# A change to a kernel

A Trainium2 kernel in raw Bass. Each change is traced through the code before it is run; then its result is given, and at the end why.

## The inputs

From the reference program:

~~~python
kernel_name = 'mk_adj_ffn_d1_adj_r2_2a3826'
~~~

The reference program's inputs, by name, type and shape:

~~~text
x: float32 [64, 128, 128]
adj: int32 [64, 128, 128]
L0_gnn_W_msg: float32 [128, 128]
L0_gnn_W_upd: float32 [128, 128]
L0_gnn_bias: float32 [128]
L0_ffn_Wr: float32 [128, 8]
L0_ffn_br: float32 [8]
L0_ffn_ln_g: float32 [8, 128]
L0_ffn_ln_b: float32 [8, 128]
L0_ffn_W1: float32 [8, 128, 512]
L0_ffn_b1: float32 [8, 512]
L0_ffn_W2: float32 [8, 512, 128]
L0_ffn_b2: float32 [8, 128]
~~~

## The kernel

This version passes the check below. Parts that the changes do not touch are left out, as marked.

~~~python
import numpy as np
import concourse.bass as bass
from concourse import mybir
from contextlib import ExitStack
F32, F16, BF16, I32 = mybir.dt.float32, mybir.dt.float16, mybir.dt.bfloat16, mybir.dt.int32
ALU = mybir.AluOpType
ACT = mybir.ActivationFunctionType
AX = mybir.AxisListType
P = 128
B, N, D = 64, 128, 128
E, H = 8, 512
C = H // P
TOKENS = B * N
EPS = 1e-5
G = 8
HG = G // 2
STEPS = B // G
PAIRS = [(a, b) for a in range(E) for b in range(a + 1, E)]
NP = len(PAIRS)
SEG = TOKENS + P
PAD_SEG = NP * SEG
TILES = TOKENS // P + NP - 1
RING = 8
MU, RS, WA, WB, TOK, ROW = D, D + 1, D + 2, D + 3, D + 4, D + 8
BIG = -3.0e38
class Done:
    def __init__(self, engine, sem):
        self.engine, self.sem, self.base, self.n = engine, sem, 0, 0
    def __call__(self, instruction):
        instruction.then_inc(self.sem, 1)
        self.n += 1
        return self.base + self.n
    def wait(self, mark):
        self.engine.wait_ge(self.sem, mark)
    def rebase(self, base):
        self.base, self.n = base, 0
def moe_gnn(nc, x, adj, W_msg, W_upd, bias, Wr, br, ln_g, ln_b, W1, b1, W2, b2, out):
    ctx = ExitStack()
    with ctx:
        def sb(name, shape, dt):
            return ctx.enter_context(nc.sbuf_tensor(name, shape, dt))
        def sem(name):
            return ctx.enter_context(nc.semaphore(name))
        rows = nc.dram_tensor("rows", (PAD_SEG + P, ROW), F32, kind="Internal").ap()
# ... lines 45 to 56 left out
        padrow = sb("padrow", [P, ROW], F32)
        wr = sb("wr", [P, E], F32)
        brb = sb("brb", [P, E], F32)
        wgnn = sb("wgnn", [P, 2 * D], F32)
        bias_rows = sb("bias_rows", [3, 2, D], F32)
        bias_rest = sb("bias_rest", [3, 2, D], F32)
        bias_part = sb("bias_part", [3, 3, 2, D], BF16)
        bias3 = sb("bias3", [3, 2, D], BF16)
        sel3 = sb("sel3", [3, 3], F32)
        w1f = sb("w1f", [P, E, H], F32)
        w2f = sb("w2f", [P, E, C, D], F32)
        w1h = [sb(f"w1h{c}", [P, E, P], F16) for c in range(C)]
        w1l = [sb(f"w1l{c}", [P, E, P], F16) for c in range(C)]
        w2h = [sb(f"w2h{c}", [P, E, D], F16) for c in range(C)]
        w2l = [sb(f"w2l{c}", [P, E, D], F16) for c in range(C)]
        b1c = [sb(f"b1c{c}", [P, E], F32) for c in range(C)]
        small_rows = sb("small_rows", [2 * E + E * C, P], F32)
        small_cols = sb("small_cols", [P, 2 * E + E * C], F32)
        b2row = sb("b2row", [2, E, D], F32)
        b2s = sb("b2s", [E, D], F32)
        b2sc = sb("b2sc", [2, E, D], F32)
        b2hi = sb("b2hi", [2, E, D], F16)
        b2t = sb("b2t", [P, E, D], F16)
        b2hi32 = sb("b2hi32", [2, E, D], F32)
        halfsel = sb("halfsel", [2, 1], F32)
        ones2 = sb("ones2", [P, P], F16)
        b1s = sb("b1s", [P, C, E], F32)
        gsc = sb("gsc", [P, E], F32)
        amax = sb("amax", [P, 4], F32)
        amax_all = sb("amax_all", [P, 4], F32)
        amw = sb("amw", [P, E], F32)
        sc = sb("sc", [P, 16], F32)
        X = sb("X", [P, 3, G, D], F32)
        ADJ = sb("ADJ", [P, 2, G, N], I32)
        AF = sb("AF", [P, 2, G, N], F32)
        XN = sb("XN", [P, 2, G, D], F32)
        XNT = sb("XNT", [P, 2, HG * P], F32)
        UH = sb("UH", [P, G, 2 * D + 1], F32)
        T = sb("T", [P, 2, HG, D], F32)
        SR = sb("SR", [P, 4, G, ROW], F32)
        XT = sb("XT", [P, G, D], F32)
        XTT = sb("XTT", [P, 2, HG * P], F32)
        st1 = sb("st1", [P, G, 6], F32)
        mv1 = sb("mv1", [P, G, 2], F32)
        ve1 = sb("ve1", [P, G], F32)
        nm1 = sb("nm1", [P, 2, G], F32)
        r1 = sb("r1", [P, G], F32)
        st2 = sb("st2", [P, G, 6], F32)
        mv2 = sb("mv2", [P, G, 2], F32)
        nm2 = sb("nm2", [P, 2, G], F32)
        ve2 = sb("ve2", [P, 2, G], F32)
        r2 = sb("r2", [P, 2, G], F32)
        dg = sb("dg", [P, 4, G], F32)
        L = sb("L", [P, 4, G, E], F32)
        rt = sb("rt", [P, 20, G], F32)
        oh = sb("oh", [P, G, NP], BF16)
        carry = sb("carry", [P, NP], BF16)
        csum = sb("csum", [P, NP], BF16)
# ... lines 115 to 126 left out
        R = sb("R", [P, RING, ROW], F32)
# ... lines 128 to 135 left out
        bank = [ctx.enter_context(nc.psum_tensor(f"bank{i}", [P, 512], F32)) for i in range(8)]
        consts = sem("consts")
        gnn_w = sem("gnn_w")
        ffn_w = sem("ffn_w")
        w1_in, w2_in = sem("w1_in"), sem("w2_in")
        x_in = [sem(f"x_in{i}") for i in range(3)]
        adj_in = [sem(f"adj_in{i}") for i in range(2)]
        dve = sem("dve_done")
        setup_pe = sem("setup_pe")
        cols_ready, scales_ready = sem("cols_ready"), sem("scales_ready")
        w1_scaled, high_ready = sem("w1_scaled"), sem("high_ready")
        amax_in = sem("amax_in")
# ... lines 148 to 162 left out
        tab_ready, fill_ready, padded = sem("tab_ready"), sem("fill_ready"), sem("padded")
        weights_ready = sem("weights_ready")
        r_in = [sem(f"r_in{i}") for i in range(RING)]
        xs_ready, xtb_done, xh_ready, xl_ready = sem("xs_ready"), sem("xtb_done"), sem("xh_ready"), sem("xl_ready")
# ... lines 167 to 171 left out
        N_GNN_W = 8
        N_FFN_W = 3
        def wait_alone(eng, semaphore, value):
            eng.wait_ge(semaphore, value)
            eng.sem_inc(passed, 1)
        def live(j, lag, n):
            return not isinstance(j, int) or 0 <= j - lag < n
        def late(j, k):
            return not isinstance(j, int) or j - k >= 0
        def stage_a(step):
            for j in range(-2, STEPS + 2):
                step(j)
        def group(n):
            return 0 <= n < STEPS
        UH_BANK = (2, 0, 1, 2)
        def messages_of(g):
            return bank[3 + g // 3][:, g % 3 * (D + 1):(g % 3 + 1) * (D + 1)]
        B_FIRST = RING
        B_LAST = B_FIRST + (TILES - 3 - B_FIRST) // RING * RING
        def near(t, th, q, k):
            return t + k, th + (q + k) // RING, (q + k) % RING
        B_BLOCK = RING // 2
        B_SURE = TOKENS // P // RING * RING
        BLOCKS = list(range(B_SURE, B_LAST + 1, B_BLOCK))
        def needed(eng, t):
            used = nc.values_load(tiles_used[0:1, 0:1], engines=[eng.engine], min_val=0, max_val=TILES,
                                  skip_runtime_bounds_check_because="TILES is the most tiles that there can be")
            return eng.If(used > t - 3)
# ... lines 200 to 219 left out
        def pad_tails(eng, first, last):
            eng.wait_ge(fill_ready, 1)
            for p in range(first, last, 4):
                ends = nc.values_load_multi_w_load_instructions(
                    fill[0:1, p:p + 4], engines=[eng.engine], min_val=0, max_val=PAD_SEG - P,
                    skip_runtime_bounds_check_because="a segment holds all tokens and a tile more")[1]
                for at in ends:
                    eng.dma_start(rows[bass.ds(at, P), :], padrow[:, :]).then_inc(padded, 16)
        def load_experts(eng, t, n):
            return nc.values_load_multi_w_load_instructions(
                experts[0:1, bass.ds(t, 1), 0:n].rearrange("o t f -> o (t f)"), engines=[eng.engine], min_val=0,
                max_val=E - 1, skip_runtime_bounds_check_because="an expert's index times 0 or 1")[1]
        @block.sync
        def _(sp):
# ... lines 234 to 249 left out
            def load_rows(t, th, q):
                at = nc.values_load(tile_row[0:1, bass.ds(t, 1)], engines=[sp.engine], min_val=0, max_val=PAD_SEG,
                                    skip_runtime_bounds_check_because="a segment's row or that of the padding")
                if late(t, RING):
                    wait_alone(sp, stored[q], 16 * th)
                sp.dma_start(R[:, q], rows[bass.ds(at, P), :]).then_inc(r_in[q], 16)
            def step(t, th, q):
                if live(t, -3, TILES):
                    load_rows(*near(t, th, q, 3))
# ... lines 259 to 261 left out
            def all_stored(tiles):
                for q in range(min(RING, tiles)):
                    sp.wait_ge(stored[q], 16 * len(range(q, tiles, RING)))
# ... lines 265 to 269 left out
        def _(pool):
            n = [0]
            def const(instruction):
                instruction.then_inc(consts, 1)
                n[0] += 1
            def settle():
                pool.wait_ge(consts, n[0])
            const(pool.memset(ident[:], 0.0))
            const(pool.memset(nhalf[:], -0.5))
            const(pool.iota(tcol[:], pattern=[[0, 1]], base=0, channel_multiplier=1,
                            allow_small_or_imprecise_dtypes=True))
            const(pool.memset(ones_b[:], 1.0))
            const(pool.memset(UH[:, :, 2 * D:], 1.0))
# ... lines 283 to 286 left out
            def deviations(n):
                pool.wait_ge(ve1_ready, 2 * (n + 1))
                if n >= 1:
                    pool.wait_ge(xn_ready, G * n)
                pool.tensor_tensor(r1[:], ve1[:], nhalf[:, 0:G], ALU.pow).then_inc(r1_ready, 1)
                pool.wait_ge(r1_ready, 2 * n + 1)
                pool.tensor_tensor(nm1[:, 1], nm1[:, 0], r1[:], ALU.mult).then_inc(r1_ready, 1)
# ... lines 294 to 299 left out
            const(pool.memset(ones2[:], 0.0))
            const(pool.memset(amax[:], 0.0))
            settle()
            const(pool.affine_select(out=tri[:], in_=tri[:], compare_op=ALU.is_ge, fill=0.0, base=-1,
                                     pattern=[[1, P]], channel_multiplier=-1))
            const(pool.iota(rev[:], pattern=[[0, G], [-1, E]], base=E, channel_multiplier=0,
                            allow_small_or_imprecise_dtypes=True))
            off = 0
            for a in range(E - 1):
                k = E - 1 - a
                const(pool.iota(keys[:, :, off:off + k], pattern=[[0, G], [-1, k]],
                                base=E * (E - a) + E - (a + 1), channel_multiplier=0,
                                allow_small_or_imprecise_dtypes=True))
                const(pool.iota(exp_a[:, off:off + k], pattern=[[0, k]], base=a, channel_multiplier=0,
                                allow_small_or_imprecise_dtypes=True))
                const(pool.iota(exp_b[:, off:off + k], pattern=[[1, k]], base=a + 1, channel_multiplier=0,
                                allow_small_or_imprecise_dtypes=True))
                off += k
            const(pool.iota(rowb[:], pattern=[[0, G], [SEG, NP]], base=0, channel_multiplier=0,
                            allow_small_or_imprecise_dtypes=True))
            const(pool.iota(halfsel[:], pattern=[[0, 1]], base=0, channel_multiplier=1,
                            allow_small_or_imprecise_dtypes=True))
            const(pool.iota(tok[:], pattern=[[P, G]], base=0, channel_multiplier=1,
                            allow_small_or_imprecise_dtypes=True))
            const(pool.iota(padrow[:, TOK:TOK + 1].bitcast(I32), pattern=[[0, 1]], base=TOKENS,
                            channel_multiplier=0))
            assert n[0] == N_CONSTS, n[0]
            def scatter(n, graphs):
                if graphs[0] == 0:
                    pool.wait_ge(pos_ready, n + 1)
                for g in graphs:
                    pool.indirect_dma_start(rows[:, :], bass.IndirectOffsetOnAxis(ap=pos[:, n % 2, g:g + 1], axis=0),
                                            SR[:, n % 4, g, :], None).then_inc(scattered[n % 4], 16)
            def step(j):
# ... lines 334 to 348 left out
                if j == 0:
                    pool.wait_ge(amax_in, 1)
                    pool.partition_all_reduce(amax_all[:], amax[:], P, RMAX).then_inc(amax_out, 1)
            stage_a(step)
            def normal(t, th, q):
                wait_alone(pool, r_in[q], 16 * (th + 1))
                if late(t, 2):
                    wait_alone(pool, xtb_done, t - 1)
                pool.tensor_scalar(xs[:, q % 2], R[:, q, 0:D], R[:, q, MU:MU + 1], R[:, q, RS:RS + 1], ALU.subtract,
                                   ALU.mult).then_inc(xs_ready, 1)
            def store(t, th, q):
                wait_alone(pool, o_ready, t + 1)
                pool.indirect_dma_start(
                    out[:, :], bass.IndirectOffsetOnAxis(ap=R[:, q, TOK:TOK + 1].bitcast(I32), axis=0),
                    o[:, q, :], None, bounds_check=TOKENS - 1, oob_is_err=False).then_inc(stored[q], 16)
            def tile(t, th, q):
                if isinstance(t, int) and t == 0:
                    for s in range(3):
                        normal(s, 0, s)
                if live(t, -3, TILES):
                    normal(*near(t, th, q, 3))
                if live(t, 2, TILES):
                    store(*near(t, th, q, -2))
            stage_b(pool, tile, TILES + 2)
        @block.scalar
        def _(act):
            act.dma_start(wgnn[:, 0:D], W_upd).then_inc(gnn_w, 16)
            act.dma_start(wgnn[:, D:], W_msg).then_inc(gnn_w, 16)
            act.dma_start(b2s[:], b2).then_inc(gnn_w, 16)
            for g in range(2):
                act.dma_start(bias_rows[:, g, :], bias.rearrange("(o d) -> o d", o=1).partition_broadcast(3))\
                    .then_inc(gnn_w, 16)
            act.dma_start(wr[:], Wr).then_inc(gnn_w, 16)
            act.dma_start(brb[:], br.rearrange("(o e) -> o e", o=1).partition_broadcast(P)).then_inc(gnn_w, 16)
            act.dma_start(b2row[:], b2.rearrange("(o e) d -> o e d", o=1).partition_broadcast(2)).then_inc(gnn_w, 16)
            act.wait_ge(consts, N_EARLY)
            nc.scalar.activation(warm[:], nhalf[:, 0:1], ACT.Exp)
            act.dma_start(small_rows[0:E, :], ln_g).then_inc(ffn_w, 16)
            act.dma_start(small_rows[E:2 * E, :], ln_b).then_inc(ffn_w, 16)
            act.dma_start(small_rows[2 * E:, :], b1.rearrange("e (c p) -> (e c) p", p=P)).then_inc(ffn_w, 16)
            act.dma_start(w1f[:], W1.rearrange("e d h -> d e h")).then_inc(w1_in, 16)
            for e in range(2):
                act.dma_start(w2f[:, e * 4:(e + 1) * 4], W2[e * 4:(e + 1) * 4].rearrange("e (c p) d -> p e c d", p=P))\
                    .then_inc(w2_in, 16)
            def step(j):
                m = j + 1
                if group(m):
                    for h in range(2):
                        act.wait_ge(xnt_done, 2 * m + h + 1)
                        nc.scalar.activation(XNT[:, h], bank[h][:], ACT.Copy).then_inc(xnt_ready, 1)
                for k in range(2 * (j - 1), min(2 * j, E + 2 * C)) if j >= 1 else ():
                    c = k % C
                    if k == 0:
                        act.wait_ge(scales_ready, 1)
                    if k < E:
                        nc.scalar.activation(w1f[:, k], w1f[:, k], ACT.Copy, scale=gsc[:, k:k + 1])\
                            .then_inc(w1_scaled, 1)
                    elif k < E + C:
                        nc.scalar.activation(w2h[c][:], w2f[:, :, c], ACT.Copy, scale=sc[:, 4:5])\
                            .then_inc(high_ready, 1)
                    else:
                        act.wait_ge(w1_scaled, E)
                        nc.scalar.activation(w1h[c][:], w1f[:, :, c * P:(c + 1) * P], ACT.Copy).then_inc(high_ready, 1)
                if group(m):
                    for k in range(4):
                        act.wait_ge(uh_done, 4 * m + k + 1)
                        if m >= 1:
                            act.wait_ge(msg_used, G * m)
                        nc.scalar.activation(UH[:, 2 * k:2 * k + 2, 0:2 * D],
                                             bank[UH_BANK[k]][:].rearrange("p (g d) -> p g d", g=2), ACT.Copy)\
                            .then_inc(uh_ready, 1)
                if group(j + 2):
                    n = j + 2
                    act.wait_ge(adj_in[n % 2], 16 * (n // 2 + 1))
                    if n >= 2:
                        act.wait_ge(msg_done, 3 * (n - 1))
                    nc.scalar.activation(AF[:, n % 2], ADJ[:, n % 2], ACT.Copy).then_inc(adj_f32, 1)
                if group(j):
                    act.wait_ge(r2_ready, 3 * j + 2)
                    if j >= 1:
                        act.wait_ge(xt_done, 2 * j)
                    for g in range(G):
                        nc.scalar.activation(XT[:, g], SR[:, j % 4, g, 0:D], ACT.Identity, bias=nm2[:, 1, g:g + 1],
# ... lines 432 to 434 left out
                    nc.scalar.activation(rt[:, 7], rt[:, 6], ACT.Exp).then_inc(ex_ready, 1)
                if group(j):
                    for h in range(2):
                        act.wait_ge(xt_done, 2 * j + h + 1)
                        nc.scalar.activation(XTT[:, h], bank[h][:], ACT.Copy).then_inc(xtt_ready, 1)
                if group(j + 2):
                    act.wait_ge(r1_ready, 2 * (n + 1))
                    if n >= 2:
                        act.wait_ge(xnt_done, 2 * (n - 1))
                    for g in range(G):
                        nc.scalar.activation(XN[:, n % 2, g], X[:, n % 3, g], ACT.Identity, bias=nm1[:, 1, g:g + 1],
                                             scale=r1[:, g:g + 1]).then_inc(xn_ready, 1)
            stage_a(step)
            nc.scalar.activation(warm[:], nhalf[:, 0:1], ACT.Gelu)
            pad_tails(act, NP // 2 // 4 * 4, NP)
            def tile(t, th, q):
                def high(t, q):
                    act.wait_ge(xtb_done, t + 1)
                    nc.scalar.activation(xh[:, q], bank[6 + q % 2][:, 0:P], ACT.Copy).then_inc(xh_ready, 1)
                def gelu(t, q, k, ex):
                    u = 2 * t + k
                    z = 2 * (q % 2) + k
                    wait_alone(act, z_done, u + 1)
                    for c in range(C):
                        nc.scalar.activation(gl[:, z, c * P:(c + 1) * P], bank[z][:, c * P:(c + 1) * P], ACT.Gelu,
                                             bias=b1c[c][:, bass.ds(ex, 1)], scale=sc[:, 2:3])\
                            .then_inc(g_ready, 1)
                if isinstance(t, int) and t == 0:
                    act.wait_ge(weights_ready, 1 + 2 * C)
                    act.wait_ge(tab_ready, 8)
                    high(0, 0)
                if live(t, -1, TILES):
                    high(t + 1, (q + 1) % RING)
                if live(t, 0, TILES):
                    ex = load_experts(act, t, 2)
                    for c in range(C):
                        for k in range(2):
                            act.lower_ap(b1c[c][:, bass.ds(ex[k], 1)])
                    gelu(t, q, 0, ex[0])
                if live(t, 0, TILES):
                    gelu(t, q, 1, ex[1])
            stage_b(act, tile, TILES)
        @block.tensor
        def _(pe):
            mm = nc.tensor.matmul
            pe.wait_ge(consts, N_EARLY)
            def small_columns():
                ns = 2 * E + E * C
                pe.wait_ge(ffn_w, 16 * N_FFN_W)
                nc.tensor.transpose(bank[7][:, 0:ns], small_rows[:, :], ident[0:ns, 0:ns]).then_inc(setup_pe, 1)
            def beta_products():
                pe.wait_ge(cols_ready, 1)
                pe.wait_ge(w1_in, 16)
                for e in range(E):
                    for c in range(C):
                        mm(bank[7][:, c * E + e:c * E + e + 1], w1f[:, e, c * P:(c + 1) * P],
                           small_cols[:, E + e:E + e + 1], start=True, stop=True).then_inc(setup_pe, 1)
            def messages(m):
                if m >= 1:
                    pe.wait_ge(uh_ready, 4 * m)
                for h in range(2):
                    pe.wait_ge(xn_ready, G * m + HG * (h + 1))
                    for g in range(HG):
                        last = nc.tensor.transpose(bank[h][:, g * P:(g + 1) * P], XN[:, m % 2, h * HG + g, :], ident[:])
                    last.then_inc(xnt_done, 1)
                if m == 0:
                    pe.wait_ge(gnn_w, 16 * N_GNN_W)
                    pe.wait_ge(bias_ready, 1)
                for k in range(4):
                    pe.wait_ge(xnt_ready, 2 * m + k // 2 + 1)
                    if k == 3:
                        pe.wait_ge(uh_ready, 4 * m + 1)
                    to = bank[UH_BANK[k]]
                    for g in range(2):
                        at = (2 * k + g) % HG * P
                        mm(to[:, g * 2 * D:(g + 1) * 2 * D], XNT[:, k // 2, at:at + P], wgnn[:], start=(g == 0),
                           stop=False)
                    mm(to[:].rearrange("p (g d) -> p g d", g=2)[:, :, 0:D], ones_b[0:3, :], bias3[:], start=False,
                       stop=True).then_inc(uh_done, 1)
                pe.wait_ge(adj_f32, m + 1)
                if m >= 1:
                    pe.wait_ge(msg_used, G * m)
                for g in range(G):
                    pe.wait_ge(uh_ready, 4 * m + g // 2 + 1)
                    last = mm(messages_of(g), AF[:, m % 2, g, :], UH[:, g, D:], start=True, stop=True)
                    if g % 3 == 2 or g == G - 1:
                        last.then_inc(msg_done, 1)
            def logits(j):
# ... lines 523 to 531 left out
                for h in range(2):
# ... lines 533 to 535 left out
                    for g in range(HG):
                        gg = h * HG + g
                        last = mm(bank[6][:, gg * E:(gg + 1) * E], XTT[:, h, g * P:(g + 1) * P], wr[:],
                                  start=True, stop=True)
                    last.then_inc(lg_done, 1)
            def ranks(n):
                pe.wait_ge(oh_ready, n + 1)
                if n >= 1:
                    pe.wait_ge(pos_ready, n)
                mm(bank[7][:, 0:G * NP], tri[:], oh[:].rearrange("p g n -> p (g n)"), start=True, stop=False)
                for k in range(1, G):
                    mm(bank[7][:, k * NP:G * NP], ones_b[:], oh[:, 0:G - k].rearrange("p g n -> p (g n)"),
                       start=False, stop=False)
                mm(bank[7][:, 0:G * NP].rearrange("p (g n) -> p g n", g=G), ones_b[:],
                   carry[:].unsqueeze(1).to_broadcast([P, G, NP]), start=False, stop=True).then_inc(rank_done, 1)
            def totals():
                pe.wait_ge(oh_ready, STEPS)
                pe.wait_ge(lg_used, STEPS)
                for g in range(G):
                    mm(bank[6][:, 0:NP], ones_b[:], oh[:, g], start=(g == 0), stop=False)
                mm(bank[6][:, 0:NP], ones_b[:], carry[:], start=False, stop=True).then_inc(total_done, 1)
            def step(j):
                if j == STEPS + 1:
                    totals()
                if group(j - 2):
                    ranks(j - 2)
                if group(j - 1):
                    logits(j - 1)
                if group(j + 1):
                    messages(j + 1)
                if j == -1:
                    small_columns()
                if j == 0:
                    beta_products()
            stage_a(step)
            pe.wait_ge(fld_ready, 1)
            for f in range(3):
                mm(bank[5][0:1, f * P:(f + 1) * P], fld[:, f:f + 1], ident[:], start=True, stop=True)\
                    .then_inc(fld_row, 1)
            pe.wait_ge(weights_ready, 1 + 2 * C)
            pe.wait_ge(tab_ready, 8)
            def turn(t, q):
                pe.wait_ge(xs_ready, t + 1)
                nc.tensor.transpose(bank[6 + q % 2][:, 0:P], xs[:, q % 2, :], ident[:]).then_inc(xtb_done, 1)
            def up(t, q, k, ex):
                z = 2 * (q % 2) + k
                if k == 0:
                    pe.wait_ge(xl_ready, t + 1)
                for c in range(C):
                    zz = bank[z][:, c * P:(c + 1) * P]
                    wh = w1h[c][:, bass.ds(ex, 1), :]
                    mm(zz, wh, xh[:, q], start=True, stop=False)
                    mm(zz, wh, xl[:, q], start=False, stop=False)
                    last = mm(zz, w1l[c][:, bass.ds(ex, 1), :], xh[:, q], start=False, stop=True)
                last.then_inc(z_done, 1)
            def down(t, q, k, ex):
                u, z = 2 * t + k, 2 * (q % 2) + k
                pe.wait_ge(h_ready, 2 * (u + 1))
                y = bank[4 + q % 2][:, k * D:(k + 1) * D]
                mm(y, ones2[:], b2t[:, bass.ds(ex, 1), :], start=True, stop=False)
                for c in range(C):
                    mm(y, hh[:, z, c * P:(c + 1) * P], w2h[c][:, bass.ds(ex, 1), :], start=False, stop=False)
                    mm(y, hh[:, z, c * P:(c + 1) * P], w2l[c][:, bass.ds(ex, 1), :], start=False, stop=False)
                    last = mm(y, hl[:, z, c * P:(c + 1) * P], w2h[c][:, bass.ds(ex, 1), :], start=False,
                              stop=(c == C - 1))
                last.then_inc(y_done, 1)
            def addresses_up(ex):
                for c in range(C):
                    for w in (w1h, w1l):
                        pe.lower_ap(w[c][:, bass.ds(ex, 1), :], for_matmul_weights=True)
            def addresses_down(ex):
                pe.lower_ap(b2t[:, bass.ds(ex, 1), :])
                for c in range(C):
                    for w in (w2h, w2l):
                        pe.lower_ap(w[c][:, bass.ds(ex, 1), :])
# ... lines 611 to 631 left out
        def _(v):
            ts, tt, stt = nc.vector.tensor_scalar, nc.vector.tensor_tensor, nc.vector.scalar_tensor_tensor
            done = Done(v, dve)
            def bias_parts():
                v.wait_ge(consts, N_EARLY)
                for k in range(3):
                    done(ts(sel3[:, k:k + 1], tcol[0:3, :], float(k), None, ALU.is_equal))
                v.wait_ge(gnn_w, 16 * N_GNN_W)
                rest = bias_rows
                for k in range(3):
                    m = done(nc.vector.tensor_copy(bias_part[:, k], rest[:]))
                    done.wait(m)
                    if k < 2:
                        m = done(tt(bias_rest[:], rest[:], bias_part[:, k], ALU.subtract))
                        rest = bias_rest
                        done.wait(m)
                m = done(ts(bias3[:], bias_part[:, 0], sel3[:, 0:1], None, ALU.mult))
                done.wait(m)
                m = done(stt(bias3[:], bias_part[:, 1], sel3[:, 1:2], bias3[:], ALU.mult, ALU.add))
                done.wait(m)
                stt(bias3[:], bias_part[:, 2], sel3[:, 2:3], bias3[:], ALU.mult, ALU.add).then_inc(bias_ready, 1)
            def columns():
                v.wait_ge(setup_pe, 1)
                nc.vector.tensor_copy(small_cols[:], bank[7][:, 0:2 * E + E * C]).then_inc(cols_ready, 1)
            def scales():
                v.wait_ge(w2_in, 32)
                v.wait_ge(gnn_w, 16 * N_GNN_W)
                done(nc.vector.tensor_reduce(amax[:, 1:2], w2f[:].rearrange("p e c d -> p (e c d)"), AX.X, ALU.max,
                                             apply_absolute_value=True))
                done(nc.vector.tensor_reduce(amax[0:E, 3:4], b2s[:], AX.X, ALU.max, apply_absolute_value=True))
                v.wait_ge(cols_ready, 1)
                done(tt(amw[:], amw[:], small_cols[:, 0:E], ALU.mult))
                v.wait_ge(setup_pe, 1 + E * C)
                mb = done(tt(b1s[:], bank[7][:, 0:E * C].rearrange("p (c e) -> p c e", c=C),
                             small_cols[:, 2 * E:].rearrange("p (e c) -> p c e", c=C), ALU.add))
                done.wait(mb)
                for c in range(C):
                    done(nc.vector.tensor_copy(b1c[c][:], b1s[:, c]))
                done(nc.vector.tensor_reduce(amax[:, 2:3], b1s[:].rearrange("p c e -> p (c e)"), AX.X, ALU.max,
                                             apply_absolute_value=True))
                nc.vector.tensor_reduce(amax[:, 0:1], amw[:], AX.X, ALU.max, apply_absolute_value=True)\
                    .then_inc(amax_in, 1)
                v.wait_ge(amax_out, 1)
                m = done(ts(sc[:, 0:1], amax_all[:, 0:1], 1e-30, None, ALU.max))
                m = done(tt(sc[:, 1:2], amax_all[:, 1:2], amax_all[:, 3:4], ALU.max))
                done.wait(m)
                done(ts(sc[:, 1:2], sc[:, 1:2], 1e-30, None, ALU.max))
                m = done(stt(sc[:, 7:8], sc[:, 0:1], float(D), amax_all[:, 2:3], ALU.mult, ALU.add))
                done.wait(m)
                m = done(ts(sc[:, 8:9], sc[:, 7:8], 1.0, None, ALU.max))
                done.wait(m)
                done(ts(sc[:, 9:10].bitcast(I32), sc[:, 0:1].bitcast(I32), 0x7F800000, None, ALU.bitwise_and))
                done(ts(sc[:, 10:11].bitcast(I32), sc[:, 1:2].bitcast(I32), 0x7F800000, None, ALU.bitwise_and))
                m = done(ts(sc[:, 11:12].bitcast(I32), sc[:, 8:9].bitcast(I32), 0x7F800000, None, ALU.bitwise_and))
                done.wait(m)
                m = done(nc.vector.reciprocal(sc[:, 12:15], sc[:, 9:12]))
                done.wait(m)
                done(ts(sc[:, 2:3], sc[:, 9:10], 2.0 ** -9, None, ALU.mult))
                done(ts(sc[:, 3:4], sc[:, 12:13], 2.0 ** 9, None, ALU.mult))
                done(ts(sc[:, 4:5], sc[:, 13:14], 2.0 ** 9, None, ALU.mult))
                done(ts(sc[:, 5:6], sc[:, 14:15], 2.0 ** 14, None, ALU.mult))
                m = done(tt(sc[:, 6:7], sc[:, 10:11], sc[:, 11:12], ALU.mult))
                done.wait(m)
                done(ts(sc[:, 6:7], sc[:, 6:7], 2.0 ** -23, None, ALU.mult))
                ts(gsc[:], small_cols[:, 0:E], sc[:, 3:4], None, ALU.mult).then_inc(scales_ready, 1)
            def b2_rows():
                done(ts(b2sc[:], b2row[:], sc[0:2, 4:5], None, ALU.mult))
                m = done(ts(ones2[0:2, :], ident[0:2, :], 0.0, sc[0:2, 5:6], ALU.mult, ALU.add))
                done.wait(m)
                m = done(nc.vector.tensor_copy(b2hi[:], b2sc[:]))
                done.wait(m)
                m = done(tt(b2hi32[:], b2sc[:], b2hi[:], ALU.subtract))
                done.wait(m)
                m = done(tt(b2hi32[:], b2hi32[:], b2hi[:], ALU.subtract))
                done.wait(m)
                stt(b2t[0:2].rearrange("p e d -> p (e d)"), b2hi32[:].rearrange("p e d -> p (e d)"), halfsel[:, 0:1],
                    b2hi[:].rearrange("p e d -> p (e d)"), ALU.mult, ALU.add)\
                    .then_inc(weights_ready, 1)
            def low_halves(c):
                v.wait_ge(high_ready, C + c + 1)
                tt(w1l[c][:], w1f[:, :, c * P:(c + 1) * P], w1h[c][:], ALU.subtract).then_inc(weights_ready, 1)
                stt(w2l[c][:], w2f[:, :, c], sc[:, 4:5], w2h[c][:], ALU.mult, ALU.subtract)\
                    .then_inc(weights_ready, 1)
            l, q1, o1_, q2 = (L[:, i] for i in range(4))
            m1, k1, m2, k2, hi, key, gap, ex, den, w1_, w2_, sw, dw, sdw, lo = (rt[:, i] for i in range(15))
            shape = [P, G, E]
            def wide(a):
                return a.unsqueeze(2).to_broadcast(shape)
            class Statistics:
                def __init__(self, rows_of, st, mv):
                    self.rows_of, self.st, self.mv, self.marks = rows_of, st, mv, []
                def one(self):
                    k = len(self.marks)
                    if k < G:
                        self.marks.append(done(nc.vector.bn_stats(self.st[:, k], self.rows_of(k))))
                    elif k < 2 * G:
                        done.wait(self.marks[k - G])
                        self.marks.append(done(nc.vector.bn_aggr(self.mv[:, k - G], self.st[:, k - G])))
                def rest(self):
                    while len(self.marks) < 2 * G:
                        self.one()
                    return self.marks[-1]
            def residual(j):
# ... lines 735 to 740 left out
                done.wait(m)
                m = done(ts(dg[:, 0], dg[:, 3], 1.0, None, ALU.max))
                done.wait(m)
                m = done(nc.vector.reciprocal(dg[:, 1], dg[:, 0]))
                done.wait(m)
                stt(dg[:, 2], dg[:, 3], 0.0, dg[:, 1], ALU.is_gt, ALU.mult).then_inc(deg_ready, 1)
                v.wait_ge(deg_ready, j + 1)
                for g in range(G):
                    stt(T[:, g // HG, g % HG], messages_of(g)[:, 0:D], dg[:, 2, g:g + 1], UH[:, g, 0:D],
                        ALU.mult, ALU.add).then_inc(msg_used, 1)
                if j >= 4:
                    v.wait_ge(scattered[j % 4], 16 * G * (j // 4))
                for h in range(2):
                    v.wait_ge(msg_used, HG * (2 * j + h + 1))
                    stt(SR[:, j % 4, h * HG:(h + 1) * HG, 0:D], T[:, h], 0.0, X[:, j % 3, h * HG:(h + 1) * HG],
                        ALU.max, ALU.add).then_inc(x2_ready, 1)
                v.wait_ge(x2_ready, 2 * (j + 1))
            def places(n, stats):
# ... lines 759 to 761 left out
                v.wait_ge(rank_done, n + 1)
                with nc.allow_low_precision(reason="whole numbers of at most 256"):
                    mc = done(nc.vector.tensor_reduce(csum[:], oh[:].rearrange("p g n -> p n g"), AX.X, ALU.add))
                mr = done(tt(rk[:], bank[7][:, 0:G * NP].rearrange("p (g n) -> p g n", g=G), rowb[:], ALU.add))
                done.wait(m)
# ... lines 767 to 772 left out
                done.wait(m)
                m = done(ts(w1_, w1_, sc[:, 6:7], None, ALU.mult))
                stats.one()
                done.wait(m)
# ... lines 777 to 783 left out
                m = done(tt(sdw, sw, dw, ALU.mult))
                mt = done(ts(tok[:], tok[:], float(G * N), None, ALU.add))
                stats.one()
                done.wait(m)
# ... lines 788 to 792 left out
                with nc.allow_low_precision(reason="sums of whole numbers below 2**24"):
                    nc.vector.tensor_reduce(pos[:, n % 2], rk[:], AX.X, ALU.add).then_inc(pos_ready, 1)
            def route(n, stats):
                v.wait_ge(lg_done, 2 * (n + 1))
# ... lines 797 to 799 left out
                v.wait_ge(lg_used, n + 1)
                m = done(nc.vector.tensor_reduce(m1, l, AX.X, ALU.max))
                stats.one()
                done.wait(m)
# ... lines 804 to 808 left out
                done.wait(m)
                m = done(nc.vector.tensor_reduce(k1, q1, AX.X, ALU.max))
                stats.one()
                done.wait(m)
                m = done(tt(o1_, rev[:], wide(k1), ALU.is_equal))
                stats.one()
                done.wait(m)
                m = done(stt(q2, o1_, BIG, l, ALU.mult, ALU.add))
                stats.one()
                done.wait(m)
                m = done(nc.vector.tensor_reduce(m2, q2, AX.X, ALU.max))
                stats.one()
                done.wait(m)
# ... lines 822 to 827 left out
                done.wait(m)
                m = done(nc.vector.tensor_reduce(k2, q1, AX.X, ALU.max))
                stats.one()
                done.wait(m)
                done(tt(lo, k1, k2, ALU.min))
                m = done(tt(hi, k1, k2, ALU.max))
                done(tt(sw, k2, k1, ALU.is_gt))
                done.wait(m)
                m = done(stt(key, hi, float(E), lo, ALU.mult, ALU.add))
                stats.one()
                done.wait(m)
                tt(oh[:], keys[:], key.unsqueeze(2).to_broadcast([P, G, NP]), ALU.is_equal).then_inc(oh_ready, 1)
            def tails():
                v.wait_ge(total_done, 1)
                m = done(nc.vector.tensor_copy(cntf[:], bank[6][:, 0:NP]))
                done(ts(cnti[:], bank[6][:, 0:NP], float(P - 1), None, ALU.add))
                done.wait(m)
                tt(fill[:], cntf[0:1], rowb[0:1, 0], ALU.add).then_inc(fill_ready, 1)
            class Nothing:
                def one(self):
                    pass
            def step(j):
# ... lines 850 to 853 left out
                if group(j):
# ... lines 855 to 860 left out
                    v.wait_ge(ve2_ready, 3 * j + 1)
                    stt(ve2[:, 1], ve2[:, 0], EPS, mv2[:, :, 1], ALU.mult, ALU.add).then_inc(ve2_ready, 1)
                if group(j + 2):
                    n = j + 2
# ... lines 865 to 885 left out
                if j == -1:
                    v.wait_ge(consts, N_CONSTS)
                    v.wait_ge(w1_in, 16)
                    done(nc.vector.tensor_reduce(amw[:], w1f[:], AX.X, ALU.max, apply_absolute_value=True))
                    columns()
                if j == 0:
# ... lines 892 to 902 left out
            a, s = 0, 1
            while s < NP:
                done(tt(inc[:, 1 - a, s:], inc[:, a, s:], inc[:, a, :NP - s], ALU.add))
                m = done(nc.vector.tensor_copy(inc[:, 1 - a, :s], inc[:, a, :s]))
                done.wait(m)
                a, s = 1 - a, 2 * s
            last = inc[:, a]
            m = done(tt(tw[:, 0], last, ntf[:], ALU.subtract))
            done.wait(m)
            done(ts(tw[:, 1], tw[:, 0], tcol[:, 0:1], None, ALU.is_le))
            m = done(ts(tw[:, 2], last, tcol[:, 0:1], None, ALU.is_gt))
            done.wait(m)
            m = done(tt(tw[:, 1], tw[:, 1], tw[:, 2], ALU.mult))
            m = done(ts(tw[:, 3], tw[:, 0], tcol[:, 0:1], -float(P), ALU.subtract, ALU.mult))
            done.wait(m)
            m = done(tt(tw[:, 3], tw[:, 3], rowb[:, 0], ALU.add))
            done.wait(m)
            m = done(ts(tw[:, 3], tw[:, 3], float(PAD_SEG), None, ALU.subtract))
            done.wait(m)
            m = done(tt(tw[:, 3], tw[:, 3], tw[:, 1], ALU.mult))
            done(tt(tw[:, 0], exp_a[:], tw[:, 1], ALU.mult))
            m = done(tt(tw[:, 2], exp_b[:], tw[:, 1], ALU.mult))
            done.wait(m)
            done(nc.vector.tensor_reduce(fld[:, 0:1], tw[:, 0], AX.X, ALU.add))
            done(nc.vector.tensor_reduce(fld[:, 1:2], tw[:, 2], AX.X, ALU.add))
            m = done(nc.vector.tensor_reduce(fld[:, 2:3], tw[:, 3], AX.X, ALU.add))
            done.wait(m)
            ts(fld[:, 2:3], fld[:, 2:3], float(PAD_SEG), None, ALU.add).then_inc(fld_ready, 1)
            b2_rows()
            low_halves(2)
            low_halves(3)
            v.wait_ge(fld_row, 3)
            for k in range(2):
                nc.vector.tensor_copy(experts[:, :, k], bank[5][0:1, k * P:(k + 1) * P]).then_inc(tab_ready, 1)
                back = 1 if k == 0 else 2
                nc.vector.tensor_copy(experts[:, back:, 3 - k], bank[5][0:1, k * P:(k + 1) * P - back])\
                    .then_inc(tab_ready, 1)
            nc.vector.memset(experts[:, 0, 3:4], 0).then_inc(tab_ready, 1)
            nc.vector.memset(experts[:, 0:2, 2:3], 0).then_inc(tab_ready, 1)
            nc.vector.tensor_copy(tiles_used[:], last[0:1, NP - 1:NP]).then_inc(tab_ready, 1)
            nc.vector.tensor_copy(tile_row[:], bank[5][0:1, 2 * P:3 * P]).then_inc(tab_ready, 1)
            def low(t, q):
                v.wait_ge(xh_ready, t + 1)
                tt(xl[:, q], bank[6 + q % 2][:, 0:P], xh[:, q], ALU.subtract).then_inc(xl_ready, 1)
            def high_half(t, q, k):
                u, z = 2 * t + k, 2 * (q % 2) + k
                v.wait_ge(g_ready, C * (u + 1))
                ts(hh[:, z], gl[:, z], sc[:, 5:6], None, ALU.mult).then_inc(h_ready, 1)
            def low_half(t, q, k):
                u, z = 2 * t + k, 2 * (q % 2) + k
                v.wait_ge(h_ready, 2 * u + 1)
                stt(hl[:, z], gl[:, z], sc[:, 5:6], hh[:, z], ALU.mult, ALU.subtract).then_inc(h_ready, 1)
            def combine_a(t, th, q):
                v.wait_ge(y_done, 2 * (t + 1))
                done(stt(o1[:, q % 2], bank[4 + q % 2][:, 0:D], R[:, q, WA:WA + 1], R[:, q, 0:D], ALU.mult,
                         ALU.add))
            def combine_b(t, th, q, a_done):
                done.wait(a_done)
                stt(o[:, q], bank[4 + q % 2][:, D:2 * D], R[:, q, WB:WB + 1], o1[:, q % 2], ALU.mult, ALU.add)\
                    .then_inc(o_ready, 1)
            def tile(t, th, q):
# ... lines 964 to 981 left out
            def rebase_b(i):
                done.rebase(before_b + RING * i - 2)
            stage_b(v, tile, TILES + 2, rebase_b)
N_CONSTS = 11 + 3 + 3 * (E - 1) + 5
N_EARLY = 6
RMAX = bass.bass_isa.ReduceOp.max
_INS = ["x", "adj", "L0_gnn_W_msg", "L0_gnn_W_upd", "L0_gnn_bias", "L0_ffn_Wr", "L0_ffn_br", "L0_ffn_ln_g",
        "L0_ffn_ln_b", "L0_ffn_W1", "L0_ffn_b1", "L0_ffn_W2", "L0_ffn_b2"]
def kernel(**inputs):
# ... lines 991 to 995 left out
    for name in _INS:
        a = _np.ascontiguousarray(inputs[name])
        arrays[f"in_{name}"] = a
        args.append(nc.dram_tensor(f"in_{name}", a.shape, mybir.dt.from_np(a.dtype), kind="ExternalInput").ap())
    out = nc.dram_tensor("out_rows", (TOKENS, D), F32, kind="ExternalOutput").ap()
# ... lines 1001 to 1004 left out
~~~

## The check

Each version is built for the chip and then run in the instruction-level simulator with its race detector on. The run must end, and the outputs must be finite and agree with the reference within bounds. A version can fail by a data race, a semaphore race, a deadlock, NaN or inf, wrong values, a read of memory that it has not written, or a refusal by the build. The simulator fills memory that was never written with NaN and refuses most reads of bytes that still belong to an earlier tile.

## Change 1, to the kernel above

~~~diff
--- before.py
+++ after.py
@@ -82,8 +82,8 @@
         ones2 = sb("ones2", [P, P], F16)
         b1s = sb("b1s", [P, C, E], F32)
         gsc = sb("gsc", [P, E], F32)
-        amax = sb("amax", [P, 4], F32)
-        amax_all = sb("amax_all", [P, 4], F32)
+        amax = sb("amax", [P, 6], F32)
+        amax_all = sb("amax_all", [P, 6], F32)
         amw = sb("amw", [P, E], F32)
         sc = sb("sc", [P, 16], F32)
         X = sb("X", [P, 3, G, D], F32)
@@ -400,6 +400,7 @@
                     c = k % C
                     if k == 0:
                         act.wait_ge(scales_ready, 1)
+                        act.wait_ge(setup_pe, 1 + E * C)
                     if k < E:
                         nc.scalar.activation(w1f[:, k], w1f[:, k], ACT.Copy, scale=gsc[:, k:k + 1])\
                             .then_inc(w1_scaled, 1)
@@ -460,7 +461,7 @@
                                              bias=b1c[c][:, bass.ds(ex, 1)], scale=sc[:, 2:3])\
                             .then_inc(g_ready, 1)
                 if isinstance(t, int) and t == 0:
-                    act.wait_ge(weights_ready, 1 + 2 * C)
+                    act.wait_ge(weights_ready, 1 + 3 * C)
                     act.wait_ge(tab_ready, 8)
                     high(0, 0)
                 if live(t, -1, TILES):
@@ -482,13 +483,11 @@
                 ns = 2 * E + E * C
                 pe.wait_ge(ffn_w, 16 * N_FFN_W)
                 nc.tensor.transpose(bank[7][:, 0:ns], small_rows[:, :], ident[0:ns, 0:ns]).then_inc(setup_pe, 1)
-            def beta_products():
-                pe.wait_ge(cols_ready, 1)
-                pe.wait_ge(w1_in, 16)
-                for e in range(E):
-                    for c in range(C):
-                        mm(bank[7][:, c * E + e:c * E + e + 1], w1f[:, e, c * P:(c + 1) * P],
-                           small_cols[:, E + e:E + e + 1], start=True, stop=True).then_inc(setup_pe, 1)
+            def beta_products(e):
+                for c in range(C):
+                    at = G * E + c * E + e
+                    mm(bank[6][:, at:at + 1], w1f[:, e, c * P:(c + 1) * P], small_cols[:, E + e:E + e + 1],
+                       start=True, stop=True).then_inc(setup_pe, 1)
             def messages(m):
                 if m >= 1:
                     pe.wait_ge(uh_ready, 4 * m)
@@ -566,13 +565,16 @@
                 if j == -1:
                     small_columns()
                 if j == 0:
-                    beta_products()
+                    pe.wait_ge(cols_ready, 1)
+                    pe.wait_ge(w1_in, 16)
+                    for e in range(E):
+                        beta_products(e)
             stage_a(step)
             pe.wait_ge(fld_ready, 1)
             for f in range(3):
                 mm(bank[5][0:1, f * P:(f + 1) * P], fld[:, f:f + 1], ident[:], start=True, stop=True)\
                     .then_inc(fld_row, 1)
-            pe.wait_ge(weights_ready, 1 + 2 * C)
+            pe.wait_ge(weights_ready, 1 + 3 * C)
             pe.wait_ge(tab_ready, 8)
             def turn(t, q):
                 pe.wait_ge(xs_ready, t + 1)
@@ -660,15 +662,13 @@
                                              apply_absolute_value=True))
                 done(nc.vector.tensor_reduce(amax[0:E, 3:4], b2s[:], AX.X, ALU.max, apply_absolute_value=True))
                 v.wait_ge(cols_ready, 1)
-                done(tt(amw[:], amw[:], small_cols[:, 0:E], ALU.mult))
-                v.wait_ge(setup_pe, 1 + E * C)
-                mb = done(tt(b1s[:], bank[7][:, 0:E * C].rearrange("p (c e) -> p c e", c=C),
-                             small_cols[:, 2 * E:].rearrange("p (e c) -> p c e", c=C), ALU.add))
-                done.wait(mb)
-                for c in range(C):
-                    done(nc.vector.tensor_copy(b1c[c][:], b1s[:, c]))
-                done(nc.vector.tensor_reduce(amax[:, 2:3], b1s[:].rearrange("p c e -> p (c e)"), AX.X, ALU.max,
+                done(nc.vector.tensor_reduce(amax[:, 5:6], amw[:], AX.X, ALU.max))
+                m = done(tt(amw[:], amw[:], small_cols[:, 0:E], ALU.mult))
+                done(nc.vector.tensor_reduce(amax[:, 4:5], small_cols[:, E:2 * E], AX.X, ALU.max,
                                              apply_absolute_value=True))
+                done(nc.vector.tensor_reduce(amax[:, 2:3], small_cols[:, 2 * E:], AX.X, ALU.max,
+                                             apply_absolute_value=True))
+                done.wait(m)
                 nc.vector.tensor_reduce(amax[:, 0:1], amw[:], AX.X, ALU.max, apply_absolute_value=True)\
                     .then_inc(amax_in, 1)
                 v.wait_ge(amax_out, 1)
@@ -677,6 +677,9 @@
                 done.wait(m)
                 done(ts(sc[:, 1:2], sc[:, 1:2], 1e-30, None, ALU.max))
                 m = done(stt(sc[:, 7:8], sc[:, 0:1], float(D), amax_all[:, 2:3], ALU.mult, ALU.add))
+                m = done(stt(sc[:, 8:9], amax_all[:, 4:5], float(D), amax_all[:, 5:6], ALU.mult, ALU.mult))
+                done.wait(m)
+                m = done(tt(sc[:, 7:8], sc[:, 7:8], sc[:, 8:9], ALU.add))
                 done.wait(m)
                 m = done(ts(sc[:, 8:9], sc[:, 7:8], 1.0, None, ALU.max))
                 done.wait(m)
@@ -694,6 +697,13 @@
                 done.wait(m)
                 done(ts(sc[:, 6:7], sc[:, 6:7], 2.0 ** -23, None, ALU.mult))
                 ts(gsc[:], small_cols[:, 0:E], sc[:, 3:4], None, ALU.mult).then_inc(scales_ready, 1)
+            def b1_columns():
+                v.wait_ge(setup_pe, 1 + E * C)
+                m = done(tt(b1s[:], bank[6][:, G * E:G * E + E * C].rearrange("p (c e) -> p c e", c=C),
+                            small_cols[:, 2 * E:].rearrange("p (e c) -> p c e", c=C), ALU.add))
+                done.wait(m)
+                for c in range(C):
+                    nc.vector.tensor_copy(b1c[c][:], b1s[:, c]).then_inc(weights_ready, 1)
             def b2_rows():
                 done(ts(b2sc[:], b2row[:], sc[0:2, 4:5], None, ALU.mult))
                 m = done(ts(ones2[0:2, :], ident[0:2, :], 0.0, sc[0:2, 5:6], ALU.mult, ALU.add))
@@ -928,6 +938,7 @@
             m = done(nc.vector.tensor_reduce(fld[:, 2:3], tw[:, 3], AX.X, ALU.add))
             done.wait(m)
             ts(fld[:, 2:3], fld[:, 2:3], float(PAD_SEG), None, ALU.add).then_inc(fld_ready, 1)
+            b1_columns()
             b2_rows()
             low_halves(2)
             low_halves(3)
~~~

### Trace

1. The hunks, in order:
 - `amax`, `amax_all` widen from `[P, 4]` to `[P, 6]`.
 - ACT step: `act.wait_ge(setup_pe, 1 + E * C)` (33) at `k == 0`.
 - ACT tile start: `weights_ready` wait goes from 9 to 13.
 - PE: `beta_products(e)` writes `bank[6]` columns 64..95 instead of `bank[7]` 0..31; its two waits move to the caller.
 - PE: its `weights_ready` wait also becomes 13.
 - DVE `scales`: the `setup_pe` wait, `b1s` and `b1c` leave; reductions into `amax` columns 5, 4 and 2 come in.
 - DVE `scales`: `sc` 8 and 7 get a beta term.
 - DVE: new `b1_columns` with 4 increments of `weights_ready`.
 - DVE: call of `b1_columns()` after `fld_ready`.

2. Widened `amax`: is each column filled before Pool reads it? `pool.memset(amax[:], 0.0)` covers all 6 columns. DVE awaits `N_CONSTS` at j = -1, before the reductions. Column 3 has only rows 0..7 from DVE, with zeros below. `partition_all_reduce(amax_all[:], amax[:], P, RMAX)` takes whole tensors of equal shape, so `amax_all` columns 4 and 5 are written. Growth is 8 bytes a partition in each, so a space sum is unnecessary.

3. Pool waits only for `amax_in` 1, raised by the reduction into column 0. Are columns 4 and 2 ordered with it? Both are earlier VectorE instructions; the Trainium skill's PSUM page on engine and sequencer instructions describes that queue as strict FIFO, and engine-attached increments fire at completion. The DRAIN holds the next op until the pipe is empty, so the increment of the last one follows the earlier ones. Column 2 was published in just this way before.

4. `amw` in `scales`: `tensor_reduce(amax[:, 5:6], amw[:], AX.X, ALU.max)` reads the plain absolute maxima, so omitting the absolute value is right. The writer is the reduction at j = -1. Is that read-after-write covered? The old `tt(amw, amw, ...)` read the same bytes at the same place without more waits, and the one added read stands just in front of it. The marks are counts on one semaphore, so any later `done.wait` covers the j = -1 mark. Part of that step is left out.

5. The next instruction, `m = done(tt(amw[:], amw[:], small_cols[:, 0:E], ALU.mult))`, overwrites `amw` just after column 5's reduction reads it. Can the write overtake the read? VectorE takes instructions in order, and the next op does not start until the pipe has emptied, so every input element was likely consumed, though no wait or explicit drain stands between the two. The hazard the skill measures is a read after a write, not this direction. The true read-after-write, column 0 from the product, has `done.wait(m)` in front.

6. `small_cols` columns 8..15 and 16..47: written by `columns()` on `cols_ready`. `scales` awaits `cols_ready` before all these reads. The transposed rows are `ln_g`, `ln_b`, `b1` in that order, so column 4 is max |beta| and column 2 is max |b1|.

7. Scale arithmetic. `sc` 7 = `sc` 0 × 128 + `amax_all` 2; `sc` 8 = (`amax_all` 4 × 128) × `amax_all` 5. `m` is then the later mark, so `done.wait(m)` covers both. `tt` adds them into `sc` 7 and a wait follows; then `ts(sc[:, 8:9], sc[:, 7:8], 1.0, ...)` reuses column 8 after its reader ended. The product |sum over d of W1·beta| is at most 128·max|beta|·max|W1|, so the bound still covers `b1s`. Does the looser bound hurt precision? `sc` 11 keeps only the exponent, `sc` 5 is 2^14 over it and `sc` 6 undoes it with the same `sc` 11. The old bound already held 128 × max|W1·gamma|; a beta of ordinary size shifts the power of two by a step or two, and the `hh`/`hl` pair carries about 22 bits. Overflow is impossible in that direction.

8. Bank 6. `at = G * E + c * E + e`: e=0,c=0 gives 64; e=4,c=2 gives 84; e=7,c=3 gives 95. Logits take `gg * E` to 0..63, totals 0..27. No bytes meet. Each beta product is a lone group with `start=True`. Later `start=True` matmuls in logits and totals clear bits of the whole bank, but the skill's PSUM page says bits and not data, so columns 64..95 stay readable. Logits itself already relies on this: 64 columns by 8 groups with `start=True`, then read together.

9. Does a beta product break someone's open group in bank 6? At j = 0 `logits(-1)` is skipped; `logits(0)` comes in PE step 1 and `totals` at step 9. No group is open. Can DVE read bank 6 at the same time? Its first read follows `lg_done`, hence after PE step 1. MATMULs complete in order.

10. `b1_columns` reads bank 6 after `fld_ready` has been raised. Can PE write bank 6 then? PE does three `fld` matmuls into bank 5 and stops at `weights_ready` 13. `totals` ended before `total_done`, awaited in `tails`, whose products precede `fld`. The next writer of bank 6 is `turn`, columns 0..127, which overlaps 64..95; it follows the wait for 13. ACT's `high(0, 0)` also follows 13.

11. Counts of `weights_ready`: `b2_rows` 1, `low_halves` 2 × 4 = 8, `b1_columns` 4, total 13 = `1 + 3 * C`. All increments are DVE's. Calls of `low_halves(0)` and `(1)` lie in left-out step lines; the old total of 9 required them. A `b1c` copy runs after `done.wait(m)` on `b1s`, so ACT's Gelu bias is ready at 13.

12. Who now protects `w1f` against ACT's in-place scaling? Formerly DVE's `setup_pe` wait led through `scales_ready`. Now ACT waits 33 itself: 1 transpose + 32 products. At j = 1 `range(0, 2)` starts with k = 0, so the wait stands before the first write of `w1f[:, 0]`. DVE's own reads of `w1f` precede `amax_in`, `amax_out` and `scales_ready`.

13. Can this new wait close a cycle? ACT in step 1 first awaits `xnt_done` 5, from `messages(2)` in PE step 1, after the beta products of PE step 0. The 33 is thus due by queue order. Before beta, PE runs `messages(1)`, which needs ACT's step 0 and `msg_used` 8 from DVE's residual(0); neither needs 33. `scales` lost a wait, so DVE blocks less.

14. Bank 7 after the move: `small_columns` writes it, `columns()` reads it, and PE awaits `cols_ready` at j = 0, before `ranks(0)` at j = 2. The removed wait leaves no bank 7 reader unordered.

15. Stage B marks: `before_b` is set in left-out lines. `rebase_b` uses `before_b` symbolically, and the printed lines carry no literal count. Operands of the new `tt` are one PSUM and one SBUF input, as a VectorE instruction may take.

16. Weighing: the riskiest new access is the late read of `bank[6][:, 64:96]`, closed by the disjoint columns and by PE's `weights_ready` 13 wait before `turn`. The second is `w1f`, closed by ACT's wait for 33. No fault has been met; small doubt remains over left-out lines and the back-to-back `amw` read and write. The forecast is that the version passes.

Verdict before the run: it passes the check (chance of passing: 88 in 100).

### Result

The version passed the check.

## Why change 1 passed

A near version deadlocked:

~~~text
DeadlockException: Deadlock detected!
simulate(): machine quiescent with 17 timeline(s) still parked — deadlock:
  core 0 I-1036: parked on SemWait { wait: SyncWait { sync_type: semaphore, id: 155, ant_name: Some("r_in0"), wait_mode: sem_ge_imm, wait_value: Some(16), wait_reg: None }, receive_overhead_ns: 8 }
  core 0 I-176: parked on SemWait { wait: SyncWait { sync_type: semaphore, id: 151, ant_name: Some("tab_ready"), wait_mode: sem_ge_imm, wait_value: Some(8), wait_reg: None }, receive_overhead_ns: 0 }
[cut]
~~~

From that version to this one:

~~~diff
--- before.py
+++ after.py
@@ -401,4 +401,5 @@
                     if k == 0:
                         act.wait_ge(scales_ready, 1)
+                        act.wait_ge(setup_pe, 1 + E * C)
                     if k < E:
                         nc.scalar.activation(w1f[:, k], w1f[:, k], ACT.Copy, scale=gsc[:, k:k + 1])\
@@ -564,4 +565,9 @@
                 if j == -1:
                     small_columns()
+                if j == 0:
+                    pe.wait_ge(cols_ready, 1)
+                    pe.wait_ge(w1_in, 16)
+                    for e in range(E):
+                        beta_products(e)
             stage_a(step)
             pe.wait_ge(fld_ready, 1)
~~~

The new weak point is the semaphore `setup_pe`. Two waits need it at `1 + E * C` = 33: ACT's before scaling `w1f` in place, and VectorE's in `b1_columns`. The transpose in `small_columns` gives 1. The other 32 come only from `for e in range(E):` / `beta_products(e)` under `if j == 0:`, with 4 products for each of 8 experts.

The near version defines `beta_products` without those calls, so `setup_pe` stays at 1. VectorE raises `fld_ready` and then parks in `b1_columns` at `v.wait_ge(setup_pe, 1 + E * C)`. The `tab_ready` increments stand after it, which matches I-176 parked on `tab_ready` 8. I-1036 on `r_in0` 16 is Pool's `normal` for the first tile; likely the SP loads wait behind the same tables. The message as printed does not show VectorE's own entry; that it stops at this wait follows from the code, since nothing else raises `setup_pe`.

ACT's added wait did not cause the hang. The near version does not have it. It states directly the order that VectorE's old `setup_pe` wait gave through `scales_ready`. In the printed code ACT's earlier wait in the same step, for `xnt_done` 5, also follows the products on PE's queue, so the new wait may be redundant. A version with the calls and without that wait was not run.

The deciding rule comes from the code: a wait for 33 needs 33 increments issued.

On a chip. No chip run of this version is shown, and a pass in the simulator leaves that open.

The trace in hindsight. The forecast was right. Step 12 counted "1 transpose + 32 products" and step 13 showed they precede ACT's wait on PE's queue; these decided it.
Step 12 is false in "DVE's own reads of `w1f` precede `amax_in`": `low_halves` reads `w1f` after `high_ready`, as the scaled copy it needs.
Step 3's "holds the next op until the pipe is empty" and step 5's "does not start until the pipe has emptied" are too absolute: the skill's Vector engine page says a next op that is not held starts earlier.
Steps 4, 11 and 15 leaned on left-out lines. In the simulator the pass settles the `weights_ready` count of 13 and the late bank 6 read.

To carry over. When a change turns a block of increments into a per-item helper and moves its waits to other engines, count the helper's calls against every wait value, and check that each in-place overwrite of what it reads still follows that full count.
